# A change to a kernel

A Trainium2 kernel in raw Bass. Each change is traced through the code before it is run; then its result is given, and at the end why.

## The inputs

The reference program's inputs, by name, type and shape:

~~~text
x: float32 [6250, 256]
src: int32 [200000]
dst: int32 [200000]
L0_gnn_W: float32 [512, 256]
L0_gnn_b: float32 [256]
L0_mix_Wqkv: float32 [256, 768]
L0_mix_Wout: float32 [256, 256]
L0_mix_gamma: float32 [256]
L0_ffn_router_w: float32 [8, 256]
L0_ffn_w1: float32 [8, 256, 256]
L0_ffn_b1: float32 [8, 256]
L0_ffn_w2: float32 [8, 256, 256]
L0_ffn_b2: float32 [8, 256]
~~~

## The kernel

This version passes the check below. Parts that the changes do not touch are left out, as marked.

~~~python
from collections import namedtuple
from contextlib import ExitStack
import concourse.bass as bass
from concourse import mybir
F32 = mybir.dt.float32
F16 = mybir.dt.float16
I32 = mybir.dt.int32
U32 = mybir.dt.uint32
ALU = mybir.AluOpType
ACT = mybir.ActivationFunctionType
AX = mybir.AxisListType
P = 128
NODES = 6250
EDGES = 200000
D = 256
KC = D // P
HEADS = 8
DH = D // HEADS
EXPERTS = 8
LN_EPS = 1e-5
NORM_FLOOR = 1e-12
SCALE = DH ** -0.5
RSQRT_MAGIC = 0x5F3759DF
RSQRT_UNSCALE = -1.0 / 8192
BLOCKS = -(-NODES // P)
LAST_ROWS = NODES - (BLOCKS - 1) * P
NODES_PAD = BLOCKS * P
EDGES_PER_NODE = EDGES // NODES
TILES = BLOCKS * P * EDGES_PER_NODE // P
EDGE_TILES = -(-EDGES // P)
TILE_NODES = P // EDGES_PER_NODE
SETS = 12
GROUP_TILES, GROUP_SPAN = 2, 11
SET_GROUPS = P // GROUP_SPAN
SET_TILES = SET_GROUPS * GROUP_TILES
SET_ROWS = SET_GROUPS * GROUP_SPAN
DENSE_TILES = SETS * SET_TILES
GROUPS_IN_ALL = SETS * SET_GROUPS
KEYS = BLOCKS * GROUP_SPAN
KEY_COLS = KEYS + KEYS % 2
HALF_HI = (range(0, BLOCKS // 2), range(BLOCKS // 2, BLOCKS))
HALF_KEYS = [slice(h.start * GROUP_SPAN, h.stop * GROUP_SPAN) for h in HALF_HI]
BUILD_BUFS = 3
DOH_RING = 8
DOH_BATCH = 4
MULT_CHUNK = 7
GATHER_TILES = EDGE_TILES - DENSE_TILES
ZONE_TILES = 16
ZONES = -(-GATHER_TILES // ZONE_TILES)
ZONE_NODES = ZONE_TILES * TILE_NODES
ZONE_BACK = (P - ZONE_NODES) // 2
SET_NODES = SET_TILES * TILE_NODES
SET_BACK = (P - SET_NODES) // 2
FAR_ZONES = TILES // ZONE_TILES
SUM_COLS = NODES_PAD + P
GROUP = 7
GROUPS = BLOCKS // GROUP
RING = 24
OH_RING = 16
OH_BATCH = 4
GATHERS_PER_WAIT = 8
LEAD = 8
HI_ON_VECTOR = GROUPS - 2
KV_BUFS = 4
LAG = 2
assert BLOCKS == GROUP * GROUPS and DENSE_TILES % DOH_BATCH == 0 and DENSE_TILES % DOH_RING == 0
C_EYE = P
C_IOTA = 384
C_MASK = 512
C_COLS = 640
WEIGHT_LOADS = 10
Q_LINKS, SPLIT_LINKS = 3, 1
HEAD_LINKS = 32
ROUTE_LINKS, PICK_LINKS = 9, 7
B1_TILES, B2_TILES = 4, 3
B1_DENSE, B2_DENSE = 2.1, 2.7
BUILD_COST, HI_COST, FINISH_COST = 0.46, 0.23, 0.6
HEAD0_TILES = (4, 4, 8)
MAIN_RATE = 2.6
# ... lines 80 to 83 left out
def zone_start(z):
    return TILE_NODES * (DENSE_TILES + z * ZONE_TILES) - ZONE_BACK
def set_start(s):
    return s * SET_NODES - SET_BACK
def sum_col(node):
    return node + ZONE_BACK
def zone_ends(tiles):
    return [j // ZONE_TILES for j in tiles if j % ZONE_TILES == ZONE_TILES - 1 or j == GATHER_TILES - 1]
def dense_pieces():
    pieces = []
    for s in range(SETS):
        for g in range(SET_GROUPS):
            pieces.append((BUILD_COST, Build(s, g)))
            if g == 2 and s:
                pieces.append((FINISH_COST, Finish(s - 1)))
        for h in range(0, BLOCKS, MULT_CHUNK):
            pieces.append((HI_COST * MULT_CHUNK, Mult(s, range(h, h + MULT_CHUNK))))
    return pieces + [(FINISH_COST, Finish(SETS - 1))]
def plan_b():
    units, pieces, given, spent, tile = [], dense_pieces(), 0.0, 0.0, 0
    for kind, tiles, budget in (("b1", B1_TILES, B1_DENSE), ("b2", B2_TILES, B2_DENSE)):
        for k in range(BLOCKS):
            given += budget
            now = []
            while pieces and spent < given:
                spent += pieces[0][0]
                now.append(pieces.pop(0)[1])
# ... lines 111 to 115 left out
UNITS, B_TILES = plan_b()
B1_UNITS, B2_UNITS = UNITS[:BLOCKS], UNITS[BLOCKS:]
HEAD0_PARTS = [range(B_TILES + sum(HEAD0_TILES[:n]), B_TILES + sum(HEAD0_TILES[:n + 1])) for n in range(3)]
MAIN_TILE = HEAD0_PARTS[-1].stop
MAIN_ZONE = -(-B_TILES // ZONE_TILES) if B_TILES % ZONE_TILES else B_TILES // ZONE_TILES
def main_steps():
    count = [0, 0] + [min(GATHER_TILES - MAIN_TILE, int(MAIN_RATE * k)) for k in range(BLOCKS * EXPERTS - LAG + 1)]
    return [(*divmod(k, EXPERTS), range(MAIN_TILE + count[k], MAIN_TILE + count[k + 1]))
            for k in range(BLOCKS * EXPERTS)]
STEPS = main_steps()
assert STEPS[-1][2].stop == GATHER_TILES
def dense_uses(pieces):
    return [("set", p.set) for p in pieces if isinstance(p, Finish)]
def use_order():
# ... lines 130 to 138 left out
    for m, e, tiles in STEPS:
        if e == 0:
            order.append(("logits", m))
        if e == 1 and m + 1 < BLOCKS:
            order.append(("q", m + 1))
        if e == 2:
# ... lines 145 to 147 left out
        order += [("zone", z) for z in zone_ends(tiles)]
        if e == EXPERTS - 1 and m + 1 < BLOCKS:
            order.append(("tokens", m + 1))
    return order
USE = {name: n for n, name in enumerate(use_order())}
HALF_OF = {(s, g, h): (s * SET_GROUPS + g) * 2 + h for s in range(SETS) for g in range(SET_GROUPS) for h in (0, 1)}
def windows_of(b):
    zones = [z for z in range(ZONES) if -P < zone_start(z) - b * P < P]
    sets = [s for s in range(SETS) if -P < set_start(s) - b * P < P]
    return sets, zones
def stand_alone(engine, passed):
    engine.sem_inc(passed, 1)
def gps_kernel(nc, x, src, dst, gnn_w, gnn_b, wqkv, wout, gamma, router_wt, w1, b1t, w2, b2, consts, out):
    with ExitStack() as ctx:
        def sb(name, cols, dt=F32, rows=P):
            return ctx.enter_context(nc.sbuf_tensor("sb_" + name, [rows, cols], dt))
        def bank(name):
            return ctx.enter_context(nc.psum_tensor("ps_" + name, [P, 512], F32))
        def sem(name):
            return ctx.enter_context(nc.semaphore(name))
        table = nc.dram_tensor("xn_table", [NODES_PAD, 2 * D], F16, kind="Internal").ap()
        xnt_dram = nc.dram_tensor("xn_transposed", [BLOCKS * P, D], F32, kind="Internal").ap()
        kv_dram = nc.dram_tensor("keys_values", [NODES_PAD, 2 * D], F32, kind="Internal").ap()
# ... lines 171 to 242 left out
        WE = EXPERTS * KC * D
        w1_sb = arena[:, 0:WE].rearrange("p (e k h) -> p e k h", e=EXPERTS, k=KC)
        w2_sb = arena[:, WE:2 * WE].rearrange("p (e k h) -> p e k h", e=EXPERTS, k=KC)
        def buf(tensor, n, first=0):
            return tensor[:, first + n * D:first + (n + 1) * D]
        def halves(ap):
            return ap.rearrange("p (k c) -> p k c", k=KC)
        def by_head(ap):
            return ap.rearrange("p (h c) -> p h c", h=HEADS)
# ... lines 252 to 367 left out
        def wait(engine, semaphore, value):
            if value > 0:
                engine.wait_ge(semaphore, value)
        def rows_of(b):
            return LAST_ROWS if b == BLOCKS - 1 else P
        def zone_bank(z):
            return zone_sum[0] if z < MAIN_ZONE else zone_sum[(z - MAIN_ZONE + 1) % 2]
# ... lines 375 to 405 left out
            def load_xb(b):
                sp.dma_start(x_b[b % 2], x[b * P:(b + 1) * P, :]).then_inc(xb_landed[b % 2], 16)
# ... lines 408 to 421 left out
            def load_kv(b):
                n, rows = b % KV_BUFS, rows_of(b)
                keys = kv_dram[b * P:b * P + rows, 0:D]
                values = kv_dram[b * P:b * P + rows, D:2 * D].rearrange("p (k c) -> p k c", k=KC)
                sp.dma_start(k_b[n][0:rows], keys).then_inc(k_landed[n], 16)
                sp.dma_start(v_b[n][0:rows, :, 0:P], values).then_inc(k_landed[n], 16)
            def load_block(b):
                sp.dma_start(xnt[b % 2], xnt_dram[b * P:(b + 1) * P, :]).then_inc(xnt_landed[b % 2], 16)
                sp.dma_start(x_in[b % 2], x[b * P:(b + 1) * P, :]).then_inc(xin_landed[b % 2], 16)
# ... lines 431 to 470 left out
            def gather(tile_idx, place, signal):
                pool.indirect_dma_start(ring3[:, place, 0:2 * D], None, table,
                                        bass.IndirectOffsetOnAxis(tile_idx, 0)).then_inc(signal, 16)
# ... lines 474 to 491 left out
        def _(pe):
# ... lines 493 to 509 left out
            def turn(use, ins):
                pe.wait_ge(turn_read, USE[use])
                for k in range(KC):
                    t = pe.transpose(turned[:, k * P:(k + 1) * P], ins[:, k * P:(k + 1) * P], eye)
                return t
            def turn_zones(tiles):
                for z in zone_ends(tiles):
                    pe.wait_ge(zone_copied, z + 1)
                    turn(("zone", z), zone_sb[z % 2]).then_inc(turn_filled, 1)
            def dense(pieces):
                for p in pieces:
                    if isinstance(p, Build):
                        build_group(p.set * SET_GROUPS + p.group)
                    elif isinstance(p, Mult):
                        multiply(p.set, p.chunk)
                    else:
                        place_set(p.set)
            def build_group(g):
                pe.wait_ge(dense_onehots, g * GROUP_TILES // DOH_BATCH + 1)
                for h in (0, 1):
                    q = g * 2 + h
                    wait(pe, half_evicted, q - BUILD_BUFS + 1)
                    keys = HALF_KEYS[h]
                    for n in range(GROUP_TILES):
                        place = (g * GROUP_TILES + n) % DOH_RING
                        mm = pe.matmul(build[q % BUILD_BUFS][:, 0:keys.stop - keys.start], lo_onehot3[:, place, :],
                                       key_onehot3[:, place, keys], start=n == 0, stop=n == GROUP_TILES - 1,
                                       skip_group_check=True)
                    mm.then_inc(half_built, 1)
            def multiply(s, chunk):
                pe.wait_ge(half_evicted, (s + 1) * SET_GROUPS * 2)
                wait(pe, set_copied, s)
                for h in chunk:
                    pe.matmul(set_sum[0:SET_ROWS, 0:D], adj3[:, h, :], rows16[:, h, 0:D], start=h == 0, stop=False,
                              skip_group_check=True)
                    mm = pe.matmul(set_sum[0:SET_ROWS, 0:D + 1], adj3[:, h, :], rows16[:, h, D:2 * D + 1],
                                   start=False, stop=h == BLOCKS - 1, skip_group_check=True)
                if chunk.stop == BLOCKS:
                    mm.then_inc(set_summed, 1)
            def place_set(s):
                pe.wait_ge(set_copied, s + 1)
                pe.wait_ge(placed, s + 1)
                pe.wait_ge(turn_read, USE["set", s])
                to = place_onehot[s % 2][0:SET_ROWS, :]
                for k in range(KC):
                    pe.matmul(turned[:, k * P:(k + 1) * P], set_sb[0:SET_ROWS, k * P:(k + 1) * P], to,
                              start=True, stop=True, skip_group_check=True)
                pe.matmul(turned[:, D:D + 1], to, set_sb[0:SET_ROWS, D:D + 1], start=True, stop=True,
                          skip_group_check=True).then_inc(turn_filled, 1)
            pe.wait_ge(far_chain, 1)
            pe.matmul(turned[:, 0:GROUPS_IN_ALL], ones[0:1, :], rel_wide[0:1, 0:DENSE_TILES:GROUP_TILES],
                      start=True, stop=True, skip_group_check=True)
            pe.wait_ge(far_chain, 4)
            for s in range(SETS):
                mm = pe.matmul(turned[0:SET_ROWS, 2 * P + s:2 * P + s + 1],
                               place_row[:, s * SET_ROWS:(s + 1) * SET_ROWS], ones[0:1, 0:1],
                               start=True, stop=True, skip_group_check=True)
            mm.then_inc(turn_filled, 1)
            pe.wait_ge(far_reduced, 1)
            pe.wait_ge(turn_read, USE["flag"])
            pe.matmul(turned[0:1, 0:1], far_max, ones[:, 0:1], start=True, stop=True).then_inc(turn_filled, 1)
            pe.wait_ge(flag_made, 1)
            some_far = pe.value_load(flag[0:1, 0:1], min_val=0, max_val=P * NODES_PAD)
            with pe.If(some_far > 0):
                with pe.Fori(0, FAR_ZONES) as z:
                    pe.wait_ge(pre_landed, (z + 1) * (16 * ZONE_TILES))
                    stand_alone(pe, passed)
                    with pe.Fori(0, BLOCKS) as w:
                        n = z * BLOCKS + w
                        pe.wait_ge(pre_onehots, n + 1)
                        for j in range(ZONE_TILES):
                            oh, rows = onehot3[:, j, :], ring3[:, j, :]
                            pe.matmul(zone_sum[0][:, 0:D], oh, rows[:, 0:D], start=j == 0, stop=False,
                                      skip_group_check=True)
                            mm = pe.matmul(zone_sum[0][:, 0:D + 1], oh, rows[:, D:2 * D + 1], start=False,
                                           stop=j == ZONE_TILES - 1, skip_group_check=True)
                        mm.then_inc(pre_summed, 1)
                        pe.wait_ge(pre_copied, n + 1)
                        pe.wait_ge(pre_added, n + 1)
                        for k in range(KC):
                            t = pe.transpose(turned[:, k * P:(k + 1) * P], zone_sb[0][:, k * P:(k + 1) * P], eye)
                        t.then_inc(pre_turned, 1)
                pe.wait_ge(pre_added, FAR_ZONES * BLOCKS + 1)
            pe.wait_ge(weights_landed, 16 * WEIGHT_LOADS)
            def keys_values(b):
                pe.wait_ge(turn_read, USE["xn", b] + 1)
                wait(pe, kv_copied, b - 1)
                for c in range(KC):
                    mm = pe.matmul(kv_bank[b % 2][:, :], halves(xnt_b[b % 2])[:, c, :], w_kv3[:, c, :],
                                   start=c == 0, stop=c == KC - 1)
                mm.then_inc(kv_filled, 1)
            for u in B1_UNITS:
                pe.wait_ge(xn_copied, u.block + 1)
                turn(("xn", u.block), xn_b).then_inc(turn_filled, 1)
                dense(u.before)
                sum_tiles(u.tiles)
                keys_values(u.block)
                dense(u.after)
                turn_zones(u.tiles)
            pe.wait_ge(k_maxed, BLOCKS + 1)
            turn("k_col", k_max).then_inc(turn_filled, 1)
            pe.wait_ge(k_chain, 3)
            turn("k_row", k_max_wide).then_inc(turn_filled, 1)
            pe.wait_ge(kv_copied, BLOCKS)
            pe.matmul(hidden[0][:, :], zeros[:, 0:P], zeros[:, 0:1].to_broadcast([P, 512]), start=True, stop=False,
                      skip_group_check=True)
            def add_context(b):
                n, rows = b % KV_BUFS, rows_of(b)
                pe.wait_ge(k_exped, b + 1)
                for c in range(KC):
                    mm = pe.matmul(context[c], k_b[n][0:rows, c * P:(c + 1) * P], v_b[n][0:rows, c, :],
                                   start=False, stop=b == BLOCKS - 1, skip_group_check=True)
                mm.then_inc(context_summed, 1)
            for u in B2_UNITS:
                dense(u.before)
                sum_tiles(u.tiles)
                add_context(u.block)
                dense(u.after)
                turn_zones(u.tiles)
            def project(b):
                pe.wait_ge(xnt_landed[b % 2], b // 2 * 16 + 16)
                wait(pe, proj_read, 2 * b)
                for c in range(KC):
                    mm = pe.matmul(proj[:, :], halves(xnt[b % 2])[:, c, :], w_aq3[:, c, :],
                                   start=c == 0, stop=c == KC - 1)
                mm.then_inc(proj_filled, 1)
            def turn_q(b):
                pe.wait_ge(q_ready, b + 1)
                sets, zones = windows_of(b)
                if sets:
                    pe.wait_ge(set_added, sets[-1] + 1)
                if zones:
                    pe.wait_ge(zone_added, zones[-1] + 1)
                turn(("q", b), q_soft)
                parts = [(set_start(s), set_deg[:, s:s + 1]) for s in sets]
                parts += [(zone_start(z), zone_deg[:, z:z + 1]) for z in zones]
                for n, (start, degrees) in enumerate(parts):
                    move = start - b * P
                    mm = pe.matmul(turned[:, D:D + 1], shifted16[:, P - move:2 * P - move], degrees,
                                   start=n == 0, stop=n == len(parts) - 1, skip_group_check=True)
                mm.then_inc(turn_filled, 1)
            def mix(b):
                pe.wait_ge(turn_read, USE["q", b] + 1)
                pe.wait_ge(proj_read, 2 * b + 1)
                for c in range(KC):
                    pe.matmul(proj[:, 0:D], sums3[:, c, sum_col(b * P):sum_col(b * P) + P], w_nb3[:, c, :],
                              start=c == 0, stop=c == KC - 1, skip_group_check=True)
                for c in range(KC):
                    mm = pe.matmul(proj[:, D:2 * D], halves(q_turned[:, 0:D])[:, c, :], w_mix3[:, c, :],
                                   start=c == 0, stop=c == KC - 1, skip_group_check=True)
                mm.then_inc(proj_filled, 1)
            def turn_tokens(b):
                pe.wait_ge(tokens_ready, b + 1)
                turn(("tokens", b), tokens).then_inc(turn_filled, 1)
            def route(b):
                pe.wait_ge(turn_read, USE["logits", b])
                for c in range(KC):
                    mm = pe.matmul(turned[:, 0:EXPERTS], halves(tokens_t[b % 2])[:, c, :], router3[:, c, :],
                                   start=c == 0, stop=c == KC - 1, skip_group_check=True)
                mm.then_inc(turn_filled, 1)
            def turn_combine(b):
                pe.wait_ge(turn_read, USE["combine", b])
                pe.wait_ge(combine_made, b + 1)
                pe.transpose(turned[0:EXPERTS, 0:P], combine[b % 2], eye).then_inc(turn_filled, 1)
            def add_b2(b):
                pe.wait_ge(turn_read, USE["bias", b])
                pe.matmul(turned[:, 0:D], combine_t, b2_row[:, :], start=True, stop=True,
                          skip_group_check=True).then_inc(turn_filled, 1)
            def up(b, e):
                wait(pe, hidden_act, b * EXPERTS + e - 1)
                for j in range(KC):
                    for c in range(KC):
                        mm = pe.matmul(hidden[e % 2][:, j * P:(j + 1) * P],
                                       w1_sb[:, e, c, j * P:(j + 1) * P], halves(tokens_t[b % 2])[:, c, :],
                                       start=c == 0, stop=c == KC - 1, skip_group_check=True)
                mm.then_inc(hidden_filled, 1)
            def down(n):
                e = n % EXPERTS
                pe.wait_ge(hidden_act, n + 1)
                wait(pe, expert_added, n - 1)
                for c in range(KC):
                    mm = pe.matmul(expert[e % 2][:, 0:D], halves(act_h[e % len(act_h)])[:, c, :], w2_sb[:, e, c, :],
                                   start=c == 0, stop=c == KC - 1, skip_group_check=True)
                mm.then_inc(expert_filled, 1)
            project(0)
            sum_tiles(HEAD0_PARTS[0])
            turn_zones(HEAD0_PARTS[0])
            turn_q(0)
            pe.wait_ge(k_chain, 6)
            turn("context", ctx_sb).then_inc(turn_filled, 1)
            sum_tiles(HEAD0_PARTS[1])
            pe.wait_ge(turn_read, USE["context"] + 1)
            pe.wait_ge(proj_read, 1)
            for c in range(KC):
                mm = pe.matmul(proj[:, c * D:(c + 1) * D], halves(ctx_t)[:, c, :], w_out3[:, c, :],
                               start=True, stop=True, skip_group_check=True)
            mm.then_inc(mix_filled, 1)
            turn_zones(HEAD0_PARTS[1])
            pe.wait_ge(mix_ready, 1)
            mix(0)
            sum_tiles(HEAD0_PARTS[2])
            turn_zones(HEAD0_PARTS[2])
            turn_tokens(0)
            project(1)
            pe.wait_ge(experts_landed, 32)
            for m, e, tiles in STEPS:
                nxt, after = m + 1 < BLOCKS, m + 2 < BLOCKS
                sum_tiles(tiles)
                if e == 0:
                    route(m)
                if e == 2:
                    if nxt:
                        mix(m + 1)
                    turn_combine(m)
                if e == 3:
                    add_b2(m)
                up(m, e)
                if m * EXPERTS + e >= LAG:
                    down(m * EXPERTS + e - LAG)
                if e == 1 and nxt:
                    turn_q(m + 1)
                turn_zones(tiles)
                if e == EXPERTS - 1:
                    if after:
                        project(m + 2)
                    if nxt:
                        turn_tokens(m + 1)
            for n in range(BLOCKS * EXPERTS - LAG, BLOCKS * EXPERTS):
                down(n)
        @block.scalar
        def _(act):
            def clear_sums(g):
                act.wait_ge(lo_made, g + 1)
                cols = sums[:, g * GROUP * D:(g + 1) * GROUP * D if g < GROUPS - 1 else KC * SUM_COLS]
                act.activation(cols, zeros[:, 0:1].to_broadcast([P, cols.shape[1]]),
                               ACT.Copy).then_inc(sums_cleared, 1)
            for g in range(GROUPS):
                act.wait_ge(rstd_made, g + 1)
                for b in range(g * GROUP, (g + 1) * GROUP):
                    xb = xn_all[:, b, :]
                    ins = act.activation(xb, xb, ACT.Identity, bias=shift[:, b:b + 1], scale=rstd[:, b:b + 1])
                ins.then_inc(xn_made, 1)
                if g < HI_ON_VECTOR:
                    act.wait_ge(xn_made, g + 1)
                    act.activation(rows16[:, g * GROUP:(g + 1) * GROUP, 0:D],
                                   xn_all[:, g * GROUP:(g + 1) * GROUP, :], ACT.Copy).then_inc(hi_made, 1)
                if g >= 2:
                    clear_sums(g - 2)
            clear_sums(GROUPS - 2)
            clear_sums(GROUPS - 1)
            act.wait_ge(flag_made, 1)
            some_far = act.value_load(flag[0:1, 0:1], min_val=0, max_val=P * NODES_PAD)
            with act.If(some_far > 0):
                with act.Fori(0, FAR_ZONES * BLOCKS) as n:
                    act.wait_ge(pre_summed, n + 2)
                    act.wait_ge(pre_added, n + 1)
                    act.activation(zone_sb[0][:, :], zone_sum[0][:, 0:D + 1], ACT.Copy).then_inc(pre_copied, 1)
                act.wait_ge(pre_added, FAR_ZONES * BLOCKS + 1)
            def copy_zones(tiles):
                for z in zone_ends(tiles):
                    act.wait_ge(tiles_used, min((z + 1) * ZONE_TILES, GATHER_TILES) + RING)
                    wait(act, zone_added, z - 1)
                    act.activation(zone_sb[z % 2][:, :], zone_bank(z)[:, 0:D + 1], ACT.Copy).then_inc(zone_copied, 1)
            def dense(pieces):
                for p in pieces:
                    if isinstance(p, Build):
                        for h in (0, 1):
                            q = (p.set * SET_GROUPS + p.group) * 2 + h
                            act.wait_ge(half_built, q + 1)
                            to = adj3[:, HALF_HI[h].start:HALF_HI[h].stop,
                                      p.group * GROUP_SPAN:(p.group + 1) * GROUP_SPAN]
                            keys = HALF_KEYS[h].stop - HALF_KEYS[h].start
                            act.activation(to, build[q % BUILD_BUFS][:, 0:keys].rearrange(
                                "p (h c) -> p h c", c=GROUP_SPAN), ACT.Copy).then_inc(half_evicted, 1)
                    elif isinstance(p, Mult) and p.chunk.stop == BLOCKS:
                        act.wait_ge(set_summed, p.set + 1)
                        if p.set:
                            act.wait_ge(turn_filled, USE["set", p.set - 1] + 1)
                        act.activation(set_sb[0:SET_ROWS, :], set_sum[0:SET_ROWS, 0:D + 1],
                                       ACT.Copy).then_inc(set_copied, 1)
            def make_xn(b):
                act.wait_ge(xb_landed[b % 2], b // 2 * 16 + 16)
                act.activation(xn_b, x_b[b % 2], ACT.Identity, bias=shift[:, b:b + 1],
                               scale=rstd[:, b:b + 1]).then_inc(xn_copied, 1)
            make_xn(0)
            for u in B1_UNITS:
                b = u.block
                act.wait_ge(turn_filled, USE["xn", b] + 1)
                wait(act, xnt_stored[b % 2], b // 2 * 16)
                act.activation(xnt_b[b % 2], turned[:, 0:D], ACT.Copy).then_inc(turn_read, 1)
                if b + 1 < BLOCKS:
                    make_xn(b + 1)
                dense(u.before)
                act.wait_ge(kv_filled, b + 1)
                wait(act, kv_stored[b % 2], b // 2 * 16)
                wait(act, k_maxed, b)
                act.activation(kv_b[b % 2], kv_bank[b % 2][:, :], ACT.Copy).then_inc(kv_copied, 1)
                copy_zones(u.tiles)
                dense(u.after)
            def exp_keys(b):
                n, rows = b % KV_BUFS, rows_of(b)
                act.wait_ge(k_shifted, b + 1)
                act.activation(k_b[n][0:rows], k_b[n][0:rows], ACT.Exp).then_inc(k_exped, 1)
            exp_keys(0)
            for u in B2_UNITS:
                if u.block + 1 < BLOCKS:
                    exp_keys(u.block + 1)
                dense(u.before)
                copy_zones(u.tiles)
                dense(u.after)
            def exp_q(b):
                act.wait_ge(proj_read, 2 * b + 1)
                act.activation(q_soft, q_soft, ACT.Exp).then_inc(q_exped, 1)
            def copy_q(b):
                act.wait_ge(turn_filled, USE["q", b] + 1)
                act.activation(q_turned, turned[:, 0:D + 1], ACT.Copy).then_inc(turn_read, 1)
            def copy_tokens(b):
                act.wait_ge(turn_filled, USE["tokens", b] + 1)
                act.activation(tokens_t[b % 2], turned[:, 0:D], ACT.Copy).then_inc(turn_read, 1)
            def gelu(b, e):
                act.wait_ge(hidden_filled, b * EXPERTS + e + 1)
                act.wait_ge(expert_filled, b * EXPERTS + e + 1)
                for j in range(KC):
                    ins = act.activation(halves(act_h[e % len(act_h)])[:, j, :], hidden[e % 2][:, j * P:(j + 1) * P],
                                         ACT.Gelu, bias=b1_col[:, e * KC + j:e * KC + j + 1])
                ins.then_inc(hidden_act, 1)
            exp_q(0)
            copy_zones(HEAD0_PARTS[0])
            copy_q(0)
            copy_zones(HEAD0_PARTS[1])
            copy_zones(HEAD0_PARTS[2])
            copy_tokens(0)
            exp_q(1)
            for m, e, tiles in STEPS:
                nxt, after = m + 1 < BLOCKS, m + 2 < BLOCKS
                copy_zones(tiles)
                if e == 2:
                    act.wait_ge(turn_filled, USE["combine", m] + 1)
                    act.activation(combine_t, turned[0:EXPERTS, 0:P], ACT.Copy).then_inc(turn_read, 1)
                gelu(m, e)
                if e == 0:
                    act.wait_ge(gap_made, m + 1)
                    act.activation(tanh_gap, gap, ACT.Tanh, scale=0.5).then_inc(tanh_made, 1)
                if nxt:
                    if e == 1:
                        copy_q(m + 1)
                    if e == EXPERTS - 1:
                        copy_tokens(m + 1)
                if e == EXPERTS - 1 and after:
                    exp_q(m + 2)
        @block.vector
        def _(dve):
            dve.sem_inc(pre_added, 1)
            class Chain:
                def __init__(self, done, before, links=0):
                    self.done, self.before, self.links = done, before, links
                def link(self, ins, meanwhile=None):
                    self.links += 1
                    ins.then_inc(self.done, 1)
                    if meanwhile:
                        next(meanwhile, None)
                    dve.wait_ge(self.done, self.before + self.links)
            def rsqrt(chain, v, y, h, bits, meanwhile=None):
                chain.link(dve.tensor_scalar(bits, v.bitcast(I32), 1, None, ALU.logical_shift_right), meanwhile)
                chain.link(dve.tensor_scalar(y.bitcast(I32), bits, -1.0, float(RSQRT_MAGIC), ALU.mult, ALU.add),
                           meanwhile)
                for _ in range(3):
                    chain.link(dve.tensor_tensor(h, v, y, ALU.mult), meanwhile)
                    chain.link(dve.scalar_tensor_tensor(out=h, in0=h, scalar=-0.5, in1=y, op0=ALU.mult,
                                                        op1=ALU.mult), meanwhile)
                    chain.link(dve.scalar_tensor_tensor(out=y, in0=h, scalar=1.5, in1=y, op0=ALU.add,
                                                        op1=ALU.mult), meanwhile)
            def rsqrt_scaled(chain, v, z, h, bits, meanwhile=None):
                chain.link(dve.tensor_scalar(bits, v.bitcast(I32), 1, None, ALU.logical_shift_right), meanwhile)
                chain.link(dve.tensor_scalar(z.bitcast(I32), bits, -1.0, float(RSQRT_MAGIC), ALU.mult, ALU.add),
                           meanwhile)
                cols = [slice(n, n + 1) for n in range(v.shape[1])]
                for three in (3.0, 3.0 * 2 ** 2, 3.0 * 16 ** 2):
                    for n in cols:
                        ins = dve.scalar_tensor_tensor(out=h[:, n], in0=z[:, n], scalar=v[:, n], in1=z[:, n],
                                                       op0=ALU.mult, op1=ALU.mult)
                    chain.link(ins, meanwhile)
                    for n in cols:
                        ins = dve.scalar_tensor_tensor(out=z[:, n], in0=h[:, n], scalar=-three, in1=z[:, n],
                                                       op0=ALU.add, op1=ALU.mult)
                    chain.link(ins, meanwhile)
            dve.memset(ones[:, :], 1.0)
            dve.memset(zeros[:, :], 0.0)
            dve.memset(far_deg[:, :], 0.0)
            def take_stats(g):
                dve.wait_ge(x_landed[g], 16)
                for b in range(GROUP):
                    ins = dve.bn_stats(stats[g % 2][:, 6 * b:6 * b + 6], xn_all[:, g * GROUP + b, :])
                    if b == GROUP - 1:
                        ins.then_inc(stats_made, 1)
                    yield
            def place_edges():
                dst_i = far.bitcast(I32)
                groups = (P, GROUPS_IN_ALL, GROUP_TILES)
                dve.wait_ge(dst_landed, 16)
                dve.wait_ge(base_made, 1)
                dve.tensor_tensor(rel_wide, dst_i, rel_wide.bitcast(I32), ALU.subtract).then_inc(far_chain, 1)
# ... lines 912 to 956 left out
            def make_lo(g):
                dve.wait_ge(hi_made, g + 1)
                rows = rows16[:, g * GROUP:(g + 1) * GROUP, :]
                dve.tensor_tensor(rows[:, :, D:2 * D], xn_all[:, g * GROUP:(g + 1) * GROUP, :],
                                  rows[:, :, 0:D], ALU.subtract).then_inc(lo_made, 1)
# ... lines 962 to 1002 left out
            def make_onehot(place, rel_col):
                return dve.tensor_scalar(onehot3[:, place, :], iota16[:, :], rel_col, None, ALU.is_equal)
# ... lines 1005 to 1026 left out
            def compare(to, numbers, pairs, cols):
                tiles = to.shape[1]
                return dve.tensor_tensor(
                    to.rearrange("p t (c two) -> p t c two", two=2),
                    numbers.rearrange("p (c two) -> p c two", two=2).unsqueeze(1).to_broadcast(
                        [P, tiles, cols // 2, 2]),
                    pairs.unsqueeze(2).to_broadcast([P, tiles, cols // 2, 2]), ALU.is_equal)
            def make_onehots(j):
                if j >= GATHER_TILES:
                    return
                tiles = min(OH_BATCH, GATHER_TILES - j)
                place = j % OH_RING
                dve.wait_ge(tiles_used, j + tiles + RING - OH_RING)
                compare(onehot3[:, place:place + tiles, :], iota16[:, :],
                        rel_pairs[:, DENSE_TILES + j:DENSE_TILES + j + tiles, :], P).then_inc(onehot_made, 1)
            def onehots(tiles):
                for j in tiles:
                    if j % OH_BATCH == 0:
                        make_onehots(j + LEAD)
                        yield
# ... lines 1047 to 1063 left out
            def make_dense_onehots(n):
                t = n * DOH_BATCH
                if t >= DENSE_TILES:
                    return
                place = t % DOH_RING
                if t >= DOH_RING:
                    dve.wait_ge(half_built, (t + DOH_BATCH - DOH_RING) // GROUP_TILES * 2)
                compare(lo_onehot3[:, place:place + DOH_BATCH, :], iota16[:, :], lo_pairs3[:, t:t + DOH_BATCH, :], P)
                compare(key_onehot3[:, place:place + DOH_BATCH, :], iota_key[:, :],
                        rel_pairs[:, t:t + DOH_BATCH, :], KEY_COLS).then_inc(dense_onehots, 1)
# ... lines 1074 to 1091 left out
            def add_set(s):
                dve.wait_ge(turn_filled, USE["set", s] + 1)
                wait(dve, set_added, s)
                first = sum_col(set_start(s))
                window = sums3[:, :, first:first + P]
                dve.tensor_copy(set_deg[:, s:s + 1], turned[:, D:D + 1])
                dve.tensor_tensor(window, turned3, window, ALU.add).then_inc(set_added, 1)
                dve.wait_ge(set_added, s + 1)
                stand_alone(dve, turn_read)
            def add_zones(tiles):
                for z in zone_ends(tiles):
                    dve.wait_ge(turn_filled, USE["zone", z] + 1)
                    wait(dve, zone_added, z)
                    first = sum_col(zone_start(z))
                    window = sums3[:, :, first:first + P]
                    dve.tensor_tensor(window, turned3, window, ALU.add).then_inc(turn_read, 1)
                    dve.tensor_copy(zone_deg[:, z:z + 1], zone_sb[z % 2][:, D:D + 1]).then_inc(zone_added, 1)
                    dve.wait_ge(turn_read, USE["zone", z] + 1)
            dve.memset(k_max, -3.0e38).then_inc(k_maxed, 1)
            def max_keys(b):
                dve.wait_ge(kv_copied, b + 1)
                dve.wait_ge(k_maxed, b + 1)
                dve.tensor_tensor(k_max, k_max, kv_b[b % 2][:, 0:D], ALU.max).then_inc(k_maxed, 1)
            for u in B1_UNITS:
# ... lines 1116 to 1120 left out
                dense(u.after)
                add_zones(u.tiles)
            max_keys(BLOCKS - 1)
            chain = Chain(k_chain, 0)
# ... lines 1125 to 1138 left out
            def shift_keys(b):
                n, rows = b % KV_BUFS, rows_of(b)
                dve.wait_ge(k_landed[n], b // KV_BUFS * 32 + 32)
                dve.tensor_tensor(k_b[n][0:rows], k_b[n][0:rows], k_max_row[0:rows],
                                  ALU.subtract).then_inc(k_shifted, 1)
            shift_keys(0)
            shift_keys(1)
            for u in B2_UNITS:
                for _ in onehots(u.tiles):
                    pass
                if u.block + 2 < BLOCKS:
                    shift_keys(u.block + 2)
                dense(u.before)
                dense(u.after)
                add_zones(u.tiles)
            k_links = chain
            def split_projection(b):
                chain = Chain(q_chain, b * Q_LINKS)
                dve.wait_ge(proj_filled, 2 * b + 1)
                dve.tensor_tensor(self_part, proj[:, 0:D], bias_row[:, :], ALU.add)
                chain.link(dve.tensor_reduce(q_max, by_head(proj[:, D:2 * D]), AX.X, ALU.max))
                dve.tensor_tensor(by_head(q_soft), by_head(proj[:, D:2 * D]),
                                  q_max.unsqueeze(2).to_broadcast([P, HEADS, DH]),
                                  ALU.subtract).then_inc(proj_read, 1)
                assert chain.links == SPLIT_LINKS
            def soften_q(b):
                chain = Chain(q_chain, b * Q_LINKS, SPLIT_LINKS)
                dve.wait_ge(q_exped, b + 1)
                chain.link(dve.tensor_reduce(q_sum, by_head(q_soft), AX.X, ALU.add))
                chain.link(dve.reciprocal(q_sum, q_sum))
                dve.tensor_tensor(by_head(q_soft), by_head(q_soft),
                                  q_sum.unsqueeze(2).to_broadcast([P, HEADS, DH]), ALU.mult).then_inc(q_ready, 1)
            def invert_degrees(b, meanwhile=None):
                chain = Chain(head_chain, b * HEAD_LINKS)
                dve.wait_ge(turn_read, USE["q", b] + 1)
                chain.link(dve.tensor_tensor(inv_deg, q_turned[:, D:D + 1], far_deg[:, b:b + 1], ALU.add), meanwhile)
                chain.link(dve.tensor_scalar(inv_deg, inv_deg, 1.0, None, ALU.max), meanwhile)
                chain.link(dve.reciprocal(inv_deg, inv_deg), meanwhile)
                return chain
            def take_parts(b, chain, meanwhile=None):
                dve.wait_ge(proj_filled, 2 * b + 2)
                dve.scalar_tensor_tensor(out=g_out, in0=proj[:, 0:D], scalar=inv_deg, in1=self_part,
                                         op0=ALU.mult, op1=ALU.add)
                chain.link(dve.bn_stats(st6, proj[:, D:2 * D]), meanwhile)
                stand_alone(dve, passed)
                chain.link(dve.bn_aggr(mv, st6), meanwhile)
                dve.scalar_tensor_tensor(out=mixed, in0=proj[:, D:2 * D], scalar=mv[:, 0:1], in1=gamma_row[:, :],
                                         op0=ALU.subtract, op1=ALU.mult).then_inc(proj_read, 1)
            def find_norms(b, chain, meanwhile=None):
                chain.link(dve.tensor_scalar(g_out, g_out, 0.0, None, ALU.max), meanwhile)
                chain.link(dve.tensor_tensor_reduce(g_square, g_out, g_out, 1.0, 0.0, ALU.mult, ALU.add,
                                                    sq_var[:, 0:1]), meanwhile)
                chain.link(dve.tensor_scalar(sq_var[:, 1:2], mv[:, 1:2], LN_EPS, None, ALU.add), meanwhile)
                rsqrt_scaled(chain, sq_var, inv_norms, h2, small_i[:, 24:26], meanwhile)
                dve.tensor_scalar(inv_norms[:, 1:2], inv_norms[:, 1:2], RSQRT_UNSCALE, None, ALU.mult)
                chain.link(dve.tensor_scalar(inv_norms[:, 0:1], inv_norms[:, 0:1], RSQRT_UNSCALE, 1.0 / NORM_FLOOR,
                                             ALU.mult, ALU.min), meanwhile)
            def join_parts(b, chain, meanwhile=None):
                dve.wait_ge(xin_landed[b % 2], b // 2 * 16 + 16)
                chain.link(dve.scalar_tensor_tensor(out=partly, in0=g_out, scalar=inv_norms[:, 0:1],
                                                    in1=x_in[b % 2], op0=ALU.mult, op1=ALU.add), meanwhile)
                chain.link(dve.scalar_tensor_tensor(out=x_mid, in0=mixed, scalar=inv_norms[:, 1:2], in1=partly,
                                                    op0=ALU.mult, op1=ALU.add), meanwhile)
                chain.link(dve.bn_stats(st6b, x_mid), meanwhile)
                stand_alone(dve, passed)
                chain.link(dve.bn_aggr(mvb, st6b), meanwhile)
                chain.link(dve.tensor_scalar(var_b, mvb[:, 1:2], LN_EPS, None, ALU.add), meanwhile)
            def make_tokens(b, chain, meanwhile=None):
                rsqrt_scaled(chain, var_b, inv_b, h_b, small_i[:, 26:27], meanwhile)
                chain.link(dve.tensor_scalar(inv_b, inv_b, RSQRT_UNSCALE, None, ALU.mult), meanwhile)
                dve.tensor_scalar(tokens, x_mid, mvb[:, 0:1], inv_b, ALU.subtract, ALU.mult).then_inc(tokens_ready, 1)
            def start_output(b, chain):
                dve.wait_ge(tokens_ready, b + 1)
                wait(dve, out_stored[b % 2], b // 2 * 16)
                chain.link(dve.tensor_tensor(out_sb[b % 2], x_mid, tokens, ALU.add))
                assert chain.links == HEAD_LINKS
            def pick(b, meanwhile):
                chain = Chain(route_chain, b * ROUTE_LINKS)
                dve.wait_ge(turn_filled, USE["logits", b] + 1)
                dve.tensor_copy(logits, turned[:, 0:EXPERTS]).then_inc(turn_read, 1)
                dve.wait_ge(turn_read, USE["logits", b] + 1)
                stand_alone(dve, passed)
                chain.link(dve.max(top8, logits), meanwhile)
                stand_alone(dve, passed)
                chain.link(dve.max_index(top_i, top8, logits), meanwhile)
                chain.link(dve.tensor_scalar(pick1, iota_e, top_i[:, 0:1], None, ALU.is_equal), meanwhile)
                chain.link(dve.scalar_tensor_tensor(out=rest, in0=pick1, scalar=-3.0e38, in1=logits,
                                                    op0=ALU.mult, op1=ALU.add), meanwhile)
                stand_alone(dve, passed)
                chain.link(dve.max(top8b, rest), meanwhile)
                dve.tensor_tensor(gap, top8[:, 0:1], top8b[:, 0:1], ALU.subtract).then_inc(gap_made, 1)
                chain.link(dve.max_index(top_ib, top8b, rest), meanwhile)
                chain.link(dve.tensor_scalar(pick2, iota_e, top_ib[:, 0:1], None, ALU.is_equal), meanwhile)
                assert chain.links == PICK_LINKS
            def weigh(b):
                chain = Chain(route_chain, b * ROUTE_LINKS, PICK_LINKS)
                dve.wait_ge(tanh_made, b + 1)
                dve.tensor_scalar(route1, tanh_gap, 0.5, 0.5, ALU.mult, ALU.add)
                chain.link(dve.tensor_scalar(route2, tanh_gap, -0.5, 0.5, ALU.mult, ALU.add))
                chain.link(dve.tensor_scalar(comb_part, pick1, route1, None, ALU.mult))
                dve.scalar_tensor_tensor(out=combine[b % 2], in0=pick2, scalar=route2, in1=comb_part,
                                         op0=ALU.mult, op1=ALU.add).then_inc(combine_made, 1)
                assert chain.links == ROUTE_LINKS
                dve.wait_ge(combine_made, b + 1)
            def add_expert(n):
                b, e = divmod(n, EXPERTS)
                dve.wait_ge(expert_filled, n + len(act_h) + 1)
                wait(dve, expert_added, n)
                dve.scalar_tensor_tensor(out=out_sb[b % 2], in0=expert[e % 2][:, 0:D],
                                         scalar=combine[b % 2][:, e:e + 1], in1=out_sb[b % 2],
                                         op0=ALU.mult, op1=ALU.add).then_inc(expert_added, 1)
            def add_bias(b):
                dve.wait_ge(turn_filled, USE["bias", b] + 1)
                dve.wait_ge(expert_added, b * EXPERTS + 1)
                dve.tensor_tensor(out_sb[b % 2], turned[:, 0:D], out_sb[b % 2], ALU.add).then_inc(turn_read, 1)
                dve.wait_ge(turn_read, USE["bias", b] + 1)
            split_projection(0)
            for _ in onehots(HEAD0_PARTS[0]):
                pass
            add_zones(HEAD0_PARTS[0])
            soften_q(0)
            chain = k_links
            meanwhile = onehots(HEAD0_PARTS[1])
            dve.wait_ge(context_summed, BLOCKS)
            for c in range(KC):
                ins = dve.reciprocal(ctx_scale[:, c:c + 1], context[c][:, P:P + 1])
            chain.link(ins, meanwhile)
            chain.link(dve.tensor_scalar(ctx_scale, ctx_scale, SCALE, None, ALU.mult), meanwhile)
            for c in range(KC):
                ins = dve.scalar_tensor_tensor(out=halves(ctx_sb)[:, c, :], in0=context[c][:, 0:P],
                                               scalar=ctx_scale[:, c:c + 1], in1=head_mask,
                                               op0=ALU.mult, op1=ALU.mult)
            chain.link(ins, meanwhile)
            dve.wait_ge(turn_filled, USE["context"] + 1)
            dve.tensor_copy(ctx_t, turned[:, 0:D]).then_inc(turn_read, 1)
            for _ in meanwhile:
                pass
            dve.wait_ge(mix_filled, 1)
            dve.tensor_copy(w_mix[:, :], proj[:, :]).then_inc(mix_ready, 1)
            add_zones(HEAD0_PARTS[1])
            dve.wait_ge(mix_ready, 1)
            meanwhile = onehots(HEAD0_PARTS[2])
            chain = invert_degrees(0, meanwhile)
            take_parts(0, chain, meanwhile)
            find_norms(0, chain, meanwhile)
            join_parts(0, chain, meanwhile)
            for _ in meanwhile:
                pass
            add_zones(HEAD0_PARTS[2])
            make_tokens(0, chain)
            start_output(0, chain)
            split_projection(1)
            heads = {}
            for m, e, tiles in STEPS:
                nxt, after = m + 1 < BLOCKS, m + 2 < BLOCKS
                meanwhile = onehots(tiles)
                if e == 0:
                    pick(m, meanwhile)
                if e == 1:
                    weigh(m)
                if e == 3:
                    add_bias(m)
                if nxt:
                    if e == 0:
                        soften_q(m + 1)
                    if e == 2:
                        heads[m] = invert_degrees(m + 1, meanwhile)
                        take_parts(m + 1, heads[m], meanwhile)
                    if e == 3:
                        find_norms(m + 1, heads[m], meanwhile)
                    if e == 4:
                        join_parts(m + 1, heads[m], meanwhile)
                    if e == 5:
                        make_tokens(m + 1, heads[m], meanwhile)
                    if e == 6:
                        start_output(m + 1, heads[m])
                for _ in meanwhile:
                    pass
                if m * EXPERTS + e >= LAG:
                    add_expert(m * EXPERTS + e - LAG)
                if e == EXPERTS - 1 and after:
                    split_projection(m + 2)
                add_zones(tiles)
            for n in range(BLOCKS * EXPERTS - LAG, BLOCKS * EXPERTS):
                add_expert(n)
def constants():
    import numpy as np
    c = np.zeros((P, C_COLS), np.float32)
    c[np.arange(P), C_EYE + np.arange(P)] = 1.0
    c[:, C_IOTA:C_IOTA + P] = np.arange(P)
    c[:, C_MASK:C_MASK + P] = np.kron(np.eye(P // DH), np.ones((DH, DH)))
    return c
def kernel(x, src, dst, L0_gnn_W, L0_gnn_b, L0_mix_Wqkv, L0_mix_Wout, L0_mix_gamma, L0_ffn_router_w,
           L0_ffn_w1, L0_ffn_b1, L0_ffn_w2, L0_ffn_b2):
    import numpy as np
    import concourse.bacc as bacc
    from concourse.bass_utils import run_bass_kernel_spmd
    x = np.asarray(x)
    src, dst = np.asarray(src), np.asarray(dst)
    spare = TILES * P - EDGES
    def by_tile(edges, filler):
        filled = np.concatenate([edges, np.full(spare, filler, edges.dtype)])
        return np.ascontiguousarray(filled.reshape(TILES, P).T)
    arrays = {
        "x": np.concatenate([x, np.repeat(x[-1:], NODES_PAD - NODES, axis=0)]),
        "src": by_tile(src, 0),
        "dst": by_tile(dst, -1),
        "gnn_w": np.asarray(L0_gnn_W),
        "gnn_b": np.asarray(L0_gnn_b).reshape(1, D),
        "wqkv": np.asarray(L0_mix_Wqkv),
        "wout": np.asarray(L0_mix_Wout),
        "gamma": np.asarray(L0_mix_gamma).reshape(1, D),
        "router_wt": np.ascontiguousarray(np.asarray(L0_ffn_router_w).T),
        "w1": np.asarray(L0_ffn_w1),
        "b1t": np.ascontiguousarray(np.asarray(L0_ffn_b1).reshape(EXPERTS * KC, P).T),
        "w2": np.asarray(L0_ffn_w2),
        "b2": np.asarray(L0_ffn_b2),
        "consts": constants(),
    }
    nc = bacc.Bacc("TRN2", target_bir_lowering=False, num_devices=1)
    args = [nc.dram_tensor(name, a.shape, mybir.dt.from_np(a.dtype), kind="ExternalInput").ap()
            for name, a in arrays.items()]
    out = nc.dram_tensor("out", (NODES, D), F32, kind="ExternalOutput").ap()
    gps_kernel(nc, *args, out)
    result = run_bass_kernel_spmd(nc, [arrays], core_ids=[0])
    return result.results[0]["out"]
~~~

## The check

Each version is built for the chip and then run in the instruction-level simulator with its race detector on. The run must end, and the outputs must be finite and agree with the reference within bounds. A version can fail by a data race, a semaphore race, a deadlock, NaN or inf, wrong values, a read of memory that it has not written, or a refusal by the build. The simulator fills memory that was never written with NaN and refuses most reads of bytes that still belong to an earlier tile.

## Change 1, to the kernel above

~~~diff
--- before.py
+++ after.py
@@ -718,8 +718,6 @@
                 if e == 0:
                     route(m)
                 if e == 2:
-                    if nxt:
-                        mix(m + 1)
                     turn_combine(m)
                 if e == 3:
                     add_b2(m)
@@ -728,12 +726,14 @@
                     down(m * EXPERTS + e - LAG)
                 if e == 1 and nxt:
                     turn_q(m + 1)
+                if e == 2 and nxt:
+                    mix(m + 1)
                 turn_zones(tiles)
                 if e == EXPERTS - 1:
+                    if nxt:
+                        turn_tokens(m + 1)
                     if after:
                         project(m + 2)
-                    if nxt:
-                        turn_tokens(m + 1)
             for n in range(BLOCKS * EXPERTS - LAG, BLOCKS * EXPERTS):
                 down(n)
         @block.scalar
~~~

### Trace

1. Hunks in order.
 - Hunk 1 removes `mix(m + 1)` from the PE's e == 2 slot before `turn_combine(m)`. It touches bank proj, `q_turned`, `turn_read`, `proj_read` and `proj_filled`.
 - Hunk 2a puts `mix(m + 1)` after `down` in the same step, before `turn_zones(tiles)`.
 - Hunk 2b, at e == 7, puts `turn_tokens(m + 1)` before `project(m + 2)`. It touches banks turned and proj, with `turn_read`, `tokens_ready`, `turn_filled` and `proj_filled`.

2. Moved mix: does anything ahead of it need it?
 - For m = 0, PE step 2 now runs `turn_combine(0)`, `up(0, 2)`, `down(0)`, `mix(1)`.
 - `turn_combine(0)` needs `combine_made` 1, from `weigh(0)` in DVE step 1.
 - `up(0, 2)` needs `hidden_act` 1, from ACT step 0.
 - `down(0)` needs `hidden_act` 1; its `expert_added` value is -1, so that wait is skipped. For m = 20, `down(160)` needs `expert_added` 159, from `add_expert(158)` in DVE step 160.
 - DVE blocks on mix only in step 2, at `dve.wait_ge(proj_filled, 2 * b + 2)`. All the increments listed come earlier. The last mix is `mix(48)` at m = 47, with the same distances. No cycle here.

3. Does `expert_filled` upset that? `gelu(0, 0)` waits for `expert_filled` 1 while `down(0)` waits for `hidden_act` 1. The passing code must therefore raise it beforehand, and `add_expert`'s `n + len(act_h) + 1` fits a start value of `len(act_h)`. That line is left out. The move leaves the order of the downs unchanged.

4. Data of the moved mix. `q_turned` is rewritten by `copy_q(m + 2)` after `turn_filled` from `turn_q(m + 2)`, a later PE matmul; matmuls complete in program order. Bank proj is guarded by `pe.wait_ge(proj_read, 2 * b + 1)`. `proj_filled` still alternates project, mix, project. This closes.

5. The e == 7 swap: what must have happened before `turn_tokens(m + 1)`?
 - It waits for `tokens_ready` m + 2, from `make_tokens` in DVE step 5, which is met.
 - `turn` then runs `pe.wait_ge(turn_read, USE[use])` with `("tokens", m + 1)`.
 - `use_order` has `order += [("zone", z) for z in zone_ends(tiles)]` immediately before the e == 7 append of tokens. A zone ending in this step's tiles therefore counts among the reads required.

6. Who reads that zone? `add_zones` on DVE: `dve.tensor_tensor(window, turned3, window, ALU.add).then_inc(turn_read, 1)`. In DVE step 7 the order is `add_expert`, then `split_projection(m + 2)`, then `add_zones(tiles)`. `split_projection(m + 2)` starts with `dve.wait_ge(proj_filled, 2 * b + 1)`, b = m + 2. Only `project(m + 2)` brings that count: after `mix(m + 1)` it stands at 2m + 4, and 2m + 5 is wanted. The PE now issues project behind `turn_tokens(m + 1)`. With such a zone, PE waits for DVE's read and DVE waits for PE's project.

7. Does a zone ever end at e == 7?
 - `count[k] = int(2.6 * (k - 2))` for k ≥ 2, so step 8m + 7 covers int(20.8m + 13) up to int(20.8m + 15.6), relative to `MAIN_TILE`.
 - Modulo 16, m = 0..9 give {13,14}, {1,2,3}, {6,7,8}, {11,12,13}, {0,1}, {5,6}, {9,10,11}, {14,15,0}, {3,4,5}, {8,9}. Their union is all sixteen residues.
 - `B_TILES` comes from a partly omitted `plan_b`. Whatever `MAIN_TILE` modulo 16 is, one of these ten steps holds a tile with `j % ZONE_TILES == ZONE_TILES - 1`.
 - GATHER_TILES is 1563 - 264 = 1299. If `B_TILES` is 7 * 49 = 343, `MAIN_TILE` is 359, and m = 2 covers relative 54..56. Tile 359 + 56 = 415 = 25 * 16 + 15 ends zone 25.
 - `after` holds for all these m.

8. Can another increment stand in for the missing read? `USE["tokens", m + 1]` equals the number of all earlier uses. Each use adds one read, and the next ACT read, `copy_tokens(m + 1)`, itself waits for `turn_filled` of the blocked transpose. `turn_read` stops one short. With no zone in the step, as at m = 0 under that `MAIN_TILE`, the swap passes: all prior reads are already issued and the transpose needs nothing from `split_projection`.

9. Weighing: the mix move closes. The tokens/project swap makes a cycle PE `turn_tokens` → DVE `add_zones` → DVE `split_projection` → PE `project`, independent of timing and reached within the first ten blocks. No race was found ahead of it. The forecast is a hang, first expected at m = 2 if `B_TILES` is 343.

Verdict before the run: it deadlocks (chance of passing: 3 in 100).

### Result

The version deadlocked.

~~~text
DeadlockException: Deadlock detected!
simulate(): machine quiescent with 15 timeline(s) still parked — deadlock:
  Core 0: PE waits for ACT, ACT waits for PE.
  The program has branches, so an instruction said to be still to come may never run.
  Core 0: PE is stuck at I-10281 (Matmult, kernel.py:513): turn_read (Sem164) is 107 and must be >= 108. ACT I-20188 (Activation, kernel.py:828) would add 1, but ACT is stuck at it; 285 more instructions would add to it.
  Core 0: ACT is stuck at I-20188 (Activation, kernel.py:828): turn_fil
~~~

## Trying a fix

Steps 5 to 7 found it: the PE, in `turn`, is at `USE["tokens", 3]`, likely 108; `turn_read` 107 lacks zone 25's read. ACT line 828 is `copy_tokens(3)`; its message is cut. `add_zones` must precede `split_projection` on DVE, which keeps the new PE order.

~~~diff
--- before.py
+++ after.py
@@ -1317,7 +1317,7 @@
                 if m * EXPERTS + e >= LAG:
                     add_expert(m * EXPERTS + e - LAG)
+                add_zones(tiles)
                 if e == EXPERTS - 1 and after:
                     split_projection(m + 2)
-                add_zones(tiles)
             for n in range(BLOCKS * EXPERTS - LAG, BLOCKS * EXPERTS):
                 add_expert(n)
~~~

DVE now reads the zone before it asks for `project(m + 2)`, matching PE's `turn_zones`, `turn_tokens`, `project`. `add_zones` needs nothing from the projection, and ACT still runs `copy_tokens` before `exp_q`. No count changes. The moved `mix` keeps its waits; the combine read's increment is ordered after those its `turn_read` wait counts. Left-out loads on the sync engine and a second fault hidden by the hang are the remaining risks, judged small. Chance of passing: 90 in 100.

The patched version passed the check.

The run confirms that zone read first, projection second ends the hang; the patched version was not run on a chip. It cures the fault. "`add_zones` must precede `split_projection`" is too strong: `project(m + 2)` back ahead of `turn_tokens(m + 1)` would serve, giving up that swap. Zone 25 and `copy_tokens(3)` rest on left-out lines. DVE gives up splitting the projection ahead of the zone's read. The moved `mix` was not tested alone.

## Why change 1 failed

The rule comes from the code: in-order waits on two engines may not close a loop. In the original kernel `project(m + 2)` came before `turn_tokens(m + 1)`, so `split_projection(m + 2)` could finish and DVE could go on to the zone's read. That protected the same DVE order. A chip executing these semaphore waits would hang too (not run).

The trace in hindsight. The forecast of the trace was right. Steps 6 to 8 decided it, and they hold. Step 7's 343 rested on the partly omitted `plan_b`. The message's 108 fits it: if the left-out start of `use_order` holds two uses, 90 uses up to and including ("tokens", 0), 14 further fixed uses and 4 zones make 108. That supports m = 2 as the first hang. Step 3 rested on an unseen start value of `expert_filled`; the patched version, which keeps the moved `mix`, passed, so that doubt closes for the simulator.

To carry over. When two blocks on one engine swap places and one waits for all earlier reads of a shared bank, check whether any of those reads stands, on its own engine, behind a wait that only the other block can meet, including reads that occur in only some loop trips.
